# A change to a kernel

A Trainium2 kernel in raw Bass. Each change is traced through the code before it is run; then its result is given, and at the end why.

## The inputs

From the reference program:

~~~python
kernel_name = 'mk_gnn_ffn_d4_gnn_r8_0a086c'
~~~

The reference program's inputs, by name, type and shape:

~~~text
x: float32 [2500, 256]
src: int32 [42500]
dst: int32 [42500]
edge_attr_64: float32 [42500, 64]
L0_gnn_We: float32 [64, 256]
L0_gnn_be: float32 [256]
L0_gnn_W: float32 [256, 256]
L0_gnn_b: float32 [256]
L0_gnn_gamma: float32 [256]
L0_gnn_beta: float32 [256]
L0_ffn_Wr: float32 [256, 8]
L0_ffn_br: float32 [8]
L0_ffn_W1: float32 [8, 256, 256]
L0_ffn_b1: float32 [8, 256]
L0_ffn_g1: float32 [8, 256]
L0_ffn_be1: float32 [8, 256]
L0_ffn_m1: float32 [8, 256]
L0_ffn_v1: float32 [8, 256]
L0_ffn_W2: float32 [8, 256, 256]
L0_ffn_b2: float32 [8, 256]
L0_ffn_g2: float32 [8, 256]
L0_ffn_be2: float32 [8, 256]
L0_ffn_m2: float32 [8, 256]
L0_ffn_v2: float32 [8, 256]
L0_ffn_Wo: float32 [8, 256, 256]
L0_ffn_bo: float32 [8, 256]
L1_gnn_W: float32 [256, 256]
L1_ffn_router_w1: float32 [256, 128]
L1_ffn_router_b1: float32 [128]
L1_ffn_router_w2: float32 [128, 6]
L1_ffn_router_b2: float32 [6]
L1_ffn_expert_w1: float32 [6, 256, 256]
L1_ffn_expert_b1: float32 [6, 256]
L1_ffn_expert_w2: float32 [6, 256, 256]
L1_ffn_expert_b2: float32 [6, 256]
L1_ffn_expert_w3: float32 [6, 256, 256]
L1_ffn_expert_b3: float32 [6, 256]
L2_gnn_W1: float32 [256, 256]
L2_gnn_b1: float32 [256]
L2_gnn_W2: float32 [256, 256]
L2_gnn_att_src: float32 [256]
L2_gnn_att_dst: float32 [256]
L2_gnn_b2: float32 [256]
L2_ffn_W_gat: float32 [256, 16]
L2_ffn_att_src: float32 [4, 4]
L2_ffn_att_dst: float32 [4, 4]
L2_ffn_b_gat: float32 [16]
L2_ffn_ln_gamma: float32 [16]
L2_ffn_ln_beta: float32 [16]
L2_ffn_W1: float32 [4, 256, 512]
L2_ffn_b1: float32 [4, 512]
L2_ffn_W2: float32 [4, 512, 256]
L2_ffn_b2: float32 [4, 256]
L2_ffn_edge_index: int32 [2, 131072]
L3_gnn_W: float32 [256, 256]
L3_ffn_router_w: float32 [8, 256]
L3_ffn_w1: float32 [8, 256, 256]
L3_ffn_b1: float32 [8, 256]
L3_ffn_w2: float32 [8, 256, 256]
L3_ffn_b2: float32 [8, 256]
~~~

## The kernel

This version passes the check below. Parts that the changes do not touch are left out, as marked.

~~~python
from contextlib import ExitStack, contextmanager
import concourse.bass as bass
from concourse import mybir
F32 = mybir.dt.float32
I32 = mybir.dt.int32
ALU = mybir.AluOpType
ACT = mybir.ActivationFunctionType
AX = mybir.AxisListType.X
ds = bass.ds
N, D = 2500, 256
P, T = 125, 20
E1, K1 = 42500, 340
E2, K2, P2 = 131072, 1024, 128
ED = 64
CH = 500
NC = N // CH
HALF = N // 2
JH = T // 2
PAIRS = N * N
BIG = 1e30
# ... lines 21 to 26 left out
GR = 4
SUPER = 4
# ... lines 29 to 32 left out
def build(nc, a, out):
    ctx = ExitStack()
    with ctx:
        def sb(name, shape, dt=F32):
            return ctx.enter_context(nc.sbuf_tensor(name, shape, dt))
        def dram(name, shape, dt=F32):
            return nc.dram_tensor(name, shape, dt, kind="Internal").ap()
# ... lines 40 to 43 left out
        def sem(name):
            if name.startswith(ACROSS):
                if name not in sems:
                    sems[name] = ctx.enter_context(nc.semaphore(name))
                return sems[name]
            names = sems.setdefault(here[0], [])
            if name not in names:
                names.append(name)
            return local[names.index(name)]
        X = sb("X", [P, T, D])
        Y = sb("Y", [P, 5280])
        XT = sb("XT", [128, 2, N])
        ROWS = sb("ROWS", [128, 8, N])
        WORK = sb("WORK", [128, 10240])
        IDENT = sb("IDENT", [128, 128])
# ... lines 59 to 67 left out
        TMP = [sb(f"TMP{i}", [P, T, 8]) for i in range(3)]
# ... lines 69 to 75 left out
        COLS = sb("COLS", [128, 6, 16])
        BO = sb("BO", [8, D])
        PS = ctx.enter_context(nc.psum_tensor("PS", [128, 8, 512], F32))
# ... lines 79 to 83 left out
        pairs1 = dram("pairs1", [PAIRS + 128 * SUPER, 1])
        pairs2 = [dram(f"pairs2_{c}", [PAIRS + 128 * SUPER, 1]) for c in range(2)]
        SPARES = sb("SPARES", [128, SUPER])
        def rows_of(table):
            return table[0:PAIRS, :].rearrange("(t p n) o -> t p (n o)", p=P, n=N)
        def blocks_of(table):
            return table[0:PAIRS, :].rearrange("(t p q m) o -> q p t (m o)", p=P, q=T, m=P)
# ... lines 91 to 98 left out
        def hold(eng, name, value):
            eng.wait_ge(sem(name), value)
            if not isinstance(value, int):
                eng.sem_inc(sem(f"tick_{eng.engine.value}"), 1)
        class Steps:
            def __init__(self, eng, name):
                self.eng, self.name, self.base, self.k = eng, name, 0, 0
            def go(self, ins):
                ins.then_inc(sem(self.name), 1)
                self.k += 1
            def wait(self, but=0):
                hold(self.eng, self.name, self.base + (self.k - but))
            def step(self, ins):
                self.go(ins)
                self.wait()
            @contextmanager
            def loop(self, count, each):
                start = self.base + self.k
                with self.eng.Fori(0, count) as i:
                    self.base, self.k = i * each + start, 0
                    yield i
                    assert self.k == each, (self.k, each)
                self.base, self.k = start + count * each, 0
        def stage_end(eng):
            n = ends[eng.engine.value] = ends.get(eng.engine.value, 0) + 1
            here[0] = n
            eng.drain().then_inc(sem("stage_done"), 1)
            if eng.engine.value == "SP":
                eng.wait_ge(sem("stage_done"), 4 * n)
                eng.sem_clear(range(local[0].num, local[-1].num + 1)).then_inc(sem("stage_go"), 1)
            eng.wait_ge(sem("stage_go"), n)
            eng.drain()
        LOADED = 32
        LANES = (slice(0, 112), slice(112, P))
        def spread(sp, name, dst, src):
            for lanes in LANES:
                sp.dma_start(dst[lanes], src[lanes], allow_slow_non_contiguous=True).then_inc(sem(name), 16)
        class Loads:
            def __init__(self, sp, name):
                self.sp, self.name, self.n = sp, name, 0
            def spread(self, dst, src):
                spread(self.sp, self.name, dst, src)
                self.n += LOADED
            def __call__(self, dst, src):
                self.sp.dma_start(dst, src, allow_slow_non_contiguous=True).then_inc(sem(self.name), 16)
                self.n += 16
            def wait(self):
                self.sp.wait_ge(sem(self.name), self.n)
        def flat(t, a0, *shape):
            n = 1
            for s in shape:
                n *= s
            v = t[:, a0:a0 + n]
            if len(shape) == 2:
                v = v.rearrange("p (a b) -> p a b", b=shape[1])
            if len(shape) == 3:
                v = v.rearrange("p (a b c) -> p a b c", b=shape[1], c=shape[2])
            return v
# ... lines 157 to 159 left out
        T_W = flat(WORK, 9728, 2, 256)
        def turn_dve(dve, s, put, evac=None):
# ... lines 162 to 167 left out
            def round_out(i):
                for u in range(TU if evac else 0):
                    hold(dve, s + "_prod", i * TU + (u + TU + 1))
                    evac(i * TU + u, PS[0:P, TU + u, :]).then_inc(sem(s + "_out"), 1)
# ... lines 172 to 195 left out
        def turn_act(act, s, nb, bs, cols=0, keep=True, evac=None):
# ... lines 197 to 199 left out
            with act.Fori(0, T // TU) as i:
# ... lines 201 to 209 left out
                for u in range(TU if evac else 0):
                    hold(act, s + "_prod", i * TU + (u + TU + 1))
                    evac(i * TU + u, PS[0:P, TU + u, :]).then_inc(sem(s + "_out"), 1)
# ... lines 213 to 251 left out
        def setup_sp(sp):
            load = Loads(sp, "setup_loaded")
# ... lines 254 to 269 left out
            load.wait()
# ... lines 271 to 273 left out
            sp.wait_ge(sem("t0_stored"), LOADED)
# ... lines 275 to 330 left out
        def edges_sp(sp):
            sp.dma_start(WE[0:ED], a["L0_gnn_We"]).then_inc(sem("we_loaded"), 16)
            def group(g, u):
                hold(sp, "edge_prod", g * GR + GR)
                sp.dma_start(EA_T[0:ED, u, :], a["edge_t"][:, ds(g * (GR * P), GR * P)]
                             if not isinstance(g, int) else a["edge_t"][:, 0:GR * P]).then_inc(sem(f"ea_loaded{u}"), 16)
            group(0, 0)
            for table in (pairs1, *pairs2):
                sp.dma_start(table[PAIRS:PAIRS + 128 * SUPER, :].rearrange("(p a) o -> p (a o)", p=64),
                             ZERO[0:64, 0:2 * SUPER]).then_inc(sem("zeroed1" if table is pairs1 else "zeroed2"), 16)
# ... lines 341 to 374 left out
        def step_keys(u, j):
            if j < GR - 1:
                at = slice(SUPER * j, SUPER * (j + 1))
                return COL2[:, u, at], CODE2[:, u, at], BEFORE2, 128
            return COLG[:, u, GR:2 * GR], CODE_P[:, u * GR:(u + 1) * GR], BEFORE1, P
        def edges_pe(pe):
# ... lines 381 to 388 left out
            def group(g, u):
# ... lines 390 to 394 left out
                for j in range(GR):
# ... lines 396 to 404 left out
                    keys, _, _, n = step_keys(u, j)
# ... lines 406 to 414 left out
        def edges_act(act):
            act.sem_inc(sem("msg_ready"), 2)
            act.sem_inc(sem("sum_kept"), 2)
            def group(g, u):
                for j in range(GR):
                    k, b, s = g * GR + j, j % 2, u * GR + j
                    hold(act, "edge_added", k + 2 * GR + 1)
                    act.activation(MSG[0:P, b, 0:D], PS[0:P, 2 + b, 0:D], ACT.Relu).then_inc(sem("msg_ready"), 1)
                    hold(act, "edge_sums", k + 1)
                    hold(act, "rows_in", k + 1)
                    act.activation(SUMMED[0:P, s, :], PS[0:P, 4 + b, 0:AGG], ACT.Copy).then_inc(sem("sum_kept"), 1)
            for_groups(act, group)
            stage_end(act)
        def edges_dve(dve):
# ... lines 429 to 437 left out
            def group(g, u):
                at = ds(g * GR, GR) if not isinstance(g, int) else slice(0, GR)
# ... lines 440 to 497 left out
        SLOTS = 2 * SUPER
# ... lines 499 to 504 left out
        def stage_pairs(pool, u, which, rows, idx, cnt, at, n):
            pool.tensor_copy(SLOT_IDX[0:rows, u, which, 0:n], idx[:, some(at, n)]).then_inc(sem("staged"), 1)
            pool.tensor_copy(SLOT_CNT[0:rows, u, which, 0:n], cnt[:, some(at, n)]).then_inc(sem("staged"), 1)
# ... lines 508 to 511 left out
        def edges_pool(pool):
            pool.sem_inc(sem("rows_in"), 8)
            pool.wait_ge(sem("t0_stored"), LOADED)
            pool.wait_ge(sem("zeroed"), 2 * (LOADED + 16))
            def gather(g, u):
                at = ds(g * GR, GR) if not isinstance(g, int) else slice(g * GR, g * GR + GR)
                hold(pool, "edge_added", g * GR + GR)
                pool.tensor_copy(GIDX[:, u * GR:(u + 1) * GR], SRCI[:, at]).then_inc(sem("gidx"), 1)
# ... lines 520 to 566 left out
        def gin_sp(sp):
            load = Loads(sp, "gin_loaded")
# ... lines 569 to 575 left out
            load.wait()
            stage_end(sp)
        def gin_dve(dve):
# ... lines 579 to 600 left out
            dve.tensor_tensor(COLS[:, 5, 0:2], COLS[:, 2, 0:2], COLS[:, 4, 0:2], ALU.subtract).then_inc(sem("gin_bn"), 1)
            IN = flat(WORK, 0, 2, 2, P)
            dve.wait_ge(sem("gin_relu"), 2)
            with dve.Fori(0, T // 2) as i:
                for u in range(2):
                    hold(dve, "gin_back", i * 2 + (u + 1))
                    dve.tensor_copy(IN[:, u], XT[:, :, ds((i * 2 + u) * P, P)]).then_inc(sem("gin_cut"), 1)
                for u in range(2):
                    hold(dve, "gin_back", i * 2 + (u + 3))
                    dve.tensor_tensor(X[:, ds(i * 2 + u, 1), :], X[:, ds(i * 2 + u, 1), :],
                                      PS[0:P, u, 0:D].unsqueeze(1), ALU.add).then_inc(sem("gin_added"), 1)
# ... lines 612 to 636 left out
        def gin_act(act):
# ... lines 638 to 647 left out
            for m in range(2):
                act.activation(XT[:, m, :], O0[:, m, :], ACT.Relu, bias=COLS[:, 5, m:m + 1],
                               scale=COLS[:, 3, m:m + 1]).then_inc(sem("gin_relu"), 1)
            stage_end(act)
        def pairs_pool(pool):
# ... lines 653 to 655 left out
            def both(i, u):
                at = i * SLOTS
# ... lines 658 to 760 left out
        def experts_act(act, s, E, M1, three, func, scaled=False):
# ... lines 762 to 765 left out
            def nonlinear(dst, src, layer, e, m, M):
                bias = ECOL[:, 2 * layer, ds(e * M + m, 1)]
                scale = ECOL[:, 2 * layer + 1, ds(e * M + m, 1)] if scaled else 1.0
# ... lines 769 to 801 left out
        ECOL = sb("ECOL", [128, 4, 16])
        def gate_bias_sp(sp, s, E, bias):
            sp.dma_start(T_W[0:E, 0, :], a[bias]).then_inc(sem(s + "_bo"), 16)
# ... lines 805 to 826 left out
        def exp_act(act, s, tag, dst, src, scale=1.0):
            act.wait_ge(sem(s + tag + "_in"), 1)
            act.activation(dst, src, ACT.Exp, scale=scale).then_inc(sem(s + tag + "_out"), 1)
# ... lines 830 to 860 left out
        def norm_sp(sp, s, w, wshape, more=()):
            load = Loads(sp, s + "_loaded")
            if w:
                load(T_W[:, :, 0:wshape], w)
            for dst, src in more:
                load(dst, src)
            load.wait()
            stage_end(sp)
# ... lines 869 to 898 left out
        def evac_to(act, dst):
            return lambda t, ps: act.activation(dst[:, ds(t, 1), :], ps[:, 0:dst.shape[-1]].unsqueeze(1), ACT.Copy)
# ... lines 901 to 909 left out
        Y256 = Y[:, 0:T * D].rearrange("p (t d) -> p t d", d=D)
# ... lines 911 to 922 left out
        def zero_banks(pe, banks, done=None):
            for b in banks:
                ins = pe.matmul(PS[0:P, b, :], ZEROS[0:1, 0:P], ZEROS[0:1, :], start=done is None,
                                stop=done is not None, skip_group_check=True)
            if done:
                ins.then_inc(sem(done), 1)
        def sums_of(j):
            return PS[0:P, j // 2, (j % 2) * D:(j % 2 + 1) * D]
        def gcn_pe(pe, s):
            pe.sem_inc(sem(s + "_rows_used"), 2)
            for h in range(2):
# ... lines 934 to 936 left out
                with pe.Fori(0, T // 2) as i:
                    for u in range(2):
                        hold(pe, f"{s}_at{u}", i * LOADED + (h * T // 2 + 1) * LOADED)
                        for j in range(JH):
                            ins = pe.matmul(sums_of(j), AT[0][u][0:P, j * P:(j + 1) * P],
                                            Y256[:, ds(i * 2 + u, 1), :], start=False, stop=False,
                                            skip_group_check=True)
# ... lines 944 to 1014 left out
        def l1f_norm_act(act):
# ... lines 1016 to 1018 left out
            for c in range(NC):
# ... lines 1020 to 1023 left out
                act.activation(LG[:, 4 * c:4 * c + 4, 0:6],
                               PS[0:P, 4 + c % 2, 0:32].rearrange("p (j e) -> p j e", e=8)[:, :, 0:6],
                               ACT.Copy).then_inc(sem("l1f_logits"), 1)
# ... lines 1027 to 1084 left out
        def blocks_sp(sp, s, tables):
            with sp.Fori(0, T // 2) as i:
                for u in range(2):
                    hold(sp, s + "_turned", i * 2 + (u + 1))
                    for c, table in enumerate(tables):
                        spread(sp, f"{s}_blocks{u}", flat(WORK, (2 * c + u) * N, T, P),
                               blocks_of(table)[ds(i * 2 + u, 1)].rearrange("q p t m -> p (q t) m"))
            stage_end(sp)
        def turn_blocks(pe, s, i, u, n_tables):
            hold(pe, f"{s}_blocks{u}", i * (LOADED * n_tables) + LOADED * n_tables)
            hold(pe, s + "_mask", i * 2 + (u + 1))
            for b in range(T):
                ins = turn_block(pe, u, b, n_tables)
            ins.then_inc(sem(s + "_turned"), 1)
        def turn_block(pe, u, b, n_tables):
            for c in range(n_tables):
                ins = pe.matmul(PS[0:P, b // 4, (b % 4) * P:(b % 4 + 1) * P],
                                flat(WORK, (2 * c + u) * N, T, P)[0:P, b, :], IDENT[0:P, 0:P],
                                start=c == 0, stop=c == n_tables - 1)
            return ins
        def mask_act(act, s, i, u, mask):
            hold(act, s + "_turned", i * 2 + (u + 3))
            hold(act, s + "_max", i * 2 + (u + 1))
# ... lines 1108 to 1127 stand in the diff
                for u in range(2):
                    hold(dve, s + "_mask", i * 2 + (u + 2))
# ... lines 1130 to 1136 stand in the diff
        def shifts_dve(dve, s, heads):
            st = Steps(dve, s + "_steps")
            src, dst, mx, r1, r2, own, src02, tmp = (g[:, :, 0:heads] for g in GAT)
# ... lines 1140 to 1142 left out
            st.go(dve.tensor_tensor(r1, dst, mx, ALU.subtract))
            st.go(dve.scalar_tensor_tensor(r2, dst, 0.2, mx, ALU.mult, ALU.subtract))
# ... lines 1145 to 1147 left out
            st.step(dve.tensor_tensor(tmp, tmp, mx, ALU.subtract))
# ... lines 1149 to 1159 left out
        def att_act(act, s, heads, parts, stage_values=None):
# ... lines 1161 to 1176 left out
        def att_dve(dve, s, heads, parts, n_tables, prob, after):
            st = Steps(dve, s + "_steps")
            dve.sem_inc(sem(s + "_prob"), 2 * heads)
# ... lines 1180 to 1207 left out
        def att_pe(pe, s, heads, parts, prob, banks, product, after=None):
            pe.sem_inc(sem(s + "_used"), 2 * heads)
# ... lines 1210 to 1236 left out
        def acc(out_, lhsT, rhs, pe):
            return pe.matmul(out_, lhsT, rhs, start=False, stop=False, skip_group_check=True)
# ... lines 1239 to 1329 left out
        def scores_dve(dve):
# ... lines 1331 to 1333 left out
            spread = lambda v: v.unsqueeze(3).to_broadcast([P, T, 4, 4])
# ... lines 1335 to 1349 left out
            st.step(dve.reciprocal(C20[3][:], C20[2][:]))
# ... lines 1351 to 1353 left out
            st.step(dve.tensor_reduce(LG[:, :, 0:4], HT16.rearrange("p t (h e) -> p t e h", e=4), AX, ALU.add))
# ... lines 1355 to 1357 left out
        def scores_act(act):
            act.wait_ge(sem("l2s_in"), 1)
            act.activation(C20[2][:], C20[1][:], ACT.Sqrt).then_inc(sem("l2s_out"), 1)
            top2_act(act, "l2s")
# ... lines 1362 to 1537 stand in the diff
                act.activation(*max_row(n), ACT.Copy).then_inc(sem("l3r_kept0"), 1)
            stage_end(act)
        def l3_rows_dve(dve):
            for n in range(1, H * NC, 2):
# ... lines 1542 to 1645 stand in the diff
            st = stats_dve(dve, "l3f")
            turn_dve(dve, "l3f", put_norm(dve))
            st.step(dve.tensor_tensor(Y256, X[:], over_last(MEAN[:], D), ALU.subtract))
            st.step(dve.tensor_tensor(Y256, Y256, over_last(RSTD[:], D), ALU.mult))
            st.step(dve.tensor_tensor(X[:], X[:], Y256, ALU.add))
# ... lines 1651 to 1654 left out
        def l3f_norm_act(act):
            stats_act(act, "l3f")
            turn_act(act, "l3f", 2, 128, 8, evac=evac_to(act, LG[:]))
            exp_act(act, "l3f", "_sm", TMP[1][:], TMP[0][:])
            stage_end(act)
        def idle(*engines):
            for eng in engines:
                stage_end(eng)
        w256 = lambda name: a[name].rearrange("(k p) n -> p k n", p=128)
        block = ctx.enter_context(nc.Block())
        @block.sync
        def _(sp):
# ... lines 1667 to 1673 left out
            norm_sp(sp, "l1n", w256("L1_gnn_W"), D)
            sp.wait_ge(sem("pairs_added"), 16 * K1)
            table_sp(sp, "l1g", [pairs1])
            l1f_norm_sp(sp)
            experts_sp(sp, "l1e", 6, 2, ("L1_ffn_expert_w1", "L1_ffn_expert_w2", "L1_ffn_expert_w3"))
            gate_bias_sp(sp, "l1e", 6, "L1_ffn_expert_b3")
            norm_sp(sp, "l2n", w256("L2_gnn_W1"), D, [(ROW[:, 0, :], bcast(a["L2_gnn_b1"], P))])
            table_sp(sp, "l2a", [pairs1])
# ... lines 1682 to 1688 stand in the diff
            l2f_norm_sp(sp)
            idle(sp)
            for c in range(2):
                sp.wait_ge(sem(f"pairs2_added{c}"), 16 * K2 // 2)
            blocks_sp(sp, "l2h", pairs2)
            idle(sp)
            idle(sp)
            att_sp(sp, "l2j", 4, HALVES, pairs2)
            idle(sp)
# ... lines 1698 to 1707 left out
            sp.wait_ge(sem("stored"), LOADED)
        @block.gpsimd
        def _(pool):
# ... lines 1711 to 1715 left out
        def _(act):
# ... lines 1717 to 1725 left out
            idle(act)
            l1f_norm_act(act)
            experts_act(act, "l1e", 6, 2, True, ACT.Relu)
            gate_bias_act(act, "l1e", 6)
            gcn_norm_act(act, "l2n")
# ... lines 1731 to 1743 stand in the diff
            scores_act(act)
# ... lines 1745 to 1751 stand in the diff
            experts_act(act, "l3e", 8, 2, False, ACT.Gelu)
            gate_bias_act(act, "l3e", 8)
        @block.vector
        def _(dve):
# ... lines 1756 to 1765 left out
            experts_dve(dve, "l1e", 6)
            gate_bias_dve(dve, "l1e", 6)
            gcn_norm_dve(dve, "l2n", 1, 2)
# ... lines 1769 to 1781 stand in the diff
            scores_dve(dve)
            experts_dve(dve, "l2e", 4)
# ... lines 1784 to 1792 left out
        def _(pe):
# ... lines 1794 to 1837 left out
    before = np.arange(128)
# ... lines 1839 to 1854 left out
~~~

## The check

Each version is built for the chip and then run in the instruction-level simulator with its race detector on. The run must end, and the outputs must be finite and agree with the reference within bounds. A version can fail by a data race, a semaphore race, a deadlock, NaN or inf, wrong values, a read of memory that it has not written, or a refusal by the build. The simulator fills memory that was never written with NaN and refuses most reads of bytes that still belong to an earlier tile. The race detector takes semaphore waits and drains, with what follows from them, as order. Queue order serves between TensorE's matmuls and transposes, except in the row-tile case below; on another engine it does not order a compute instruction's write after an earlier compute instruction's read, whatever the distance. It also counts as data races, when nothing orders them, two engines on one PSUM bank and 32-partition quadrant, reads included; two matmuls from different row tiles of one tiling mode into one bank and quadrant; and two Pool instructions in which different Q7 cores both read or both write the same 16 partitions, the cores being counted from each operand's start partition. A wait on an engine's compute instruction covers its earlier compute instructions. Most reads of SBUF or PSUM bytes last written under another tensor's name are refused, padding included.

## Change 1, to the kernel above

~~~diff
--- before.py
+++ after.py
@@ -1108,20 +1108,49 @@
             act.activation(mask, PS[0:P, 0:5, 0:CH], ACT.Relu, bias=CONST[0:P, 0:1],
                            scale=-BIG).then_inc(sem(s + "_mask"), 1)
         MASK = [ROWS[0:P, r, :].rearrange("p (c n) -> p c n", n=CH) for r in (4, 6)]
-        MXS = sb("MXS", [P, 40])
+        MXS = sb("MXS", [P, 80])
+        MASK_B = [ROWS[0:P, r, 0:N // 2].bitcast(mybir.dt.bfloat16).rearrange("p (c n) -> p c n", n=CH) for r in (4, 6)]
+        mask_t = dram("mask_t", [T, P, N], mybir.dt.bfloat16)
+        def l2m_sp(sp):
+            def keep(n, i, u):
+                hold(sp, "l2m_mask", n + 2)
+                spread(sp, f"l2m_kept{u}", mask_t[ds(n, 1)].rearrange("t p n -> p (t n)")
+                       if not isinstance(n, int) else mask_t[n], MASK_B[u].rearrange("p c n -> p (c n)"))
+            def load(n, u):
+                hold(sp, "l2m_turned", n + 1)
+                spread(sp, f"l2m_blocks{u}", flat(WORK, u * N, T, P),
+                       blocks_of(pairs1)[ds(n, 1) if not isinstance(n, int) else slice(n, n + 1)]
+                       .rearrange("q p t m -> p (q t) m"))
+            load(0, 0)
+            with sp.Fori(0, T // 2 - 1) as i:
+                load(i * 2 + 1, 1)
+                keep(i * 2, i, 0)
+                load(i * 2 + 2, 0)
+                keep(i * 2 + 1, i, 1)
+            load(T - 1, 1)
+            keep(T - 2, 0, 0)
+            keep(T - 1, 0, 1)
+            for u in range(2):
+                sp.wait_ge(sem(f"l2m_kept{u}"), LOADED * (T // 2 + 1))
+            stage_end(sp)
         def nbmax_pe(pe, s, n_tables):
             pe.sem_inc(sem(s + "_turned"), 2)
             with pe.Fori(0, T // 2) as i:
                 for u in range(2):
                     turn_blocks(pe, s, i, u, n_tables)
             stage_end(pe)
-        def nbmax_act(act, s):
+        def nbmax_act(act, s, masks):
             act.sem_inc(sem(s + "_mask"), 1)
+            if s == "l2m":
+                for u in range(2):
+                    act.sem_inc(sem(f"l2m_kept{u}"), LOADED)
             with act.Fori(0, T // 2) as i:
                 for u in range(2):
-                    mask_act(act, s, i, u, MASK[u])
+                    if s == "l2m":
+                        hold(act, f"l2m_kept{u}", i * LOADED + LOADED)
+                    mask_act(act, s, i, u, masks[u])
             stage_end(act)
-        def nbmax_dve(dve, s, heads):
+        def nbmax_dve(dve, s, heads, masks):
             st = Steps(dve, s + "_steps")
             dve.sem_inc(sem(s + "_max"), 2)
             with st.loop(T // 2, 2 * heads) as i:
@@ -1130,7 +1159,7 @@
                     hold(dve, s + "_max", i * 2 + (u + 2))
                     for h in range(heads):
                         st.step(dve.tensor_tensor_reduce(ROWS[0:P, 5, :], ROWS[0:P, h, :],
-                                                         MASK[u].rearrange("p c n -> p (c n)"), 1.0, -BIG, ALU.subtract, ALU.max, MXS[:, h:h + 1]))
+                                                         masks[u].rearrange("p c n -> p (c n)"), 1.0, -BIG, ALU.subtract, ALU.max, MXS[:, h:h + 1]))
                     dve.tensor_copy(GAT[2][:, ds(i * 2 + u, 1), 0:heads], MXS[:, 0:heads].unsqueeze(1)
                                     ).then_inc(sem(s + "_max"), 1)
             stage_end(dve)
@@ -1362,176 +1391,119 @@
             stage_end(act)
         H, DH = 8, 32
         BF16 = mybir.dt.bfloat16
-        HI, MID, LO = 0, 1, 2
-        SOURCE_PARTS = ((HI, MID, HI), (MID, LO, HI))
-        TARGET_PARTS = ((HI, HI, MID), (MID, HI, LO))
-        MOVES = [sum(v.count(q) for v in TARGET_PARTS) + 4 * sum(v.count(q) for v in SOURCE_PARTS)
-                 for q in (HI, MID, LO)]
-        KR = 3 * DH
-        VW = DH + 1
-        V33 = Y[:, 0:T * H * VW].rearrange("p (t h e) -> p t h e", h=H, e=VW)
-        TARGET = [ROWS[:, 4 * m:4 * m + 4, :].rearrange("p a b -> p (a b)").bitcast(BF16)
-                  .rearrange("p (h n) -> p h n", h=H) for m in range(2)]
-        PART = flat(WORK, 2048, 6000).bitcast(BF16).rearrange("p (q h n) -> p q h n", q=3, h=H)[0:DH]
-        SOURCE = [flat(WORK, 7500 + 1000 * u, 1000).bitcast(BF16).rearrange("p (m h n) -> p m h n", m=2, h=H)
-                  for u in range(2)]
-        MASK3 = (flat(WORK, 5000, NC, CH)[0:P], XT[0:P, 0, :].rearrange("p (c n) -> p c n", n=CH))
+        G4 = H // 2
+        HT = ROWS[:, 0:2, :]
+        NEG_ROW = ROWS[:, 2, :].bitcast(BF16).rearrange("p (m n) -> p m n", m=2)
+        ONES_B, NIDENT_B, IDENT_B = (ROWS[:, 3, 64 * q:64 * q + 64].bitcast(BF16) for q in range(3))
+        ONES_32 = ROWS[0:P, 3, 192:192 + DH]
+        MASK_IN = [flat(WORK, u * (N // 2), N // 2).bitcast(BF16) for u in range(4)]
         MX3 = G
-        source_tiles = dram("source_tiles", [T, KR, 2, H * P], BF16)
-        NEGS = sb("NEGS", [P, KR + T * H * 3], BF16)
-        NEG = [NEGS[:, KR:].rearrange("p (t h q) -> p t h q", h=H, q=3)[:, :, :, q] for q in range(3)]
-        IDENT_B = flat(WORK, 0, 64)[0:P].bitcast(BF16)
+        NEGS = sb("NEGS", [P, 96 + T * H * 3], BF16)
+        NEG = [NEGS[:, 96:].rearrange("p (t h q) -> p t h q", h=H, q=3)[:, :, :, q] for q in range(3)]
+        def group(g, n=DH):
+            return slice(DH * g, DH * g + n)
         def l3_norm_sp(sp):
-            load = Loads(sp, "l3g_loaded")
-            load(T_W, w256("L3_gnn_Wt"))
-            for q in (HI, MID, LO):
-                sp.sem_inc(sem(f"l3g_moved{q}"), 16 * MOVES[q])
-            with sp.Fori(0, NC) as c:
-                for q in (HI, MID, LO):
-                    hold(sp, "l3g_part", c * 6 + (2 * q + 8))
-                    for m in range(2):
-                        for b in range(3):
-                            rows = slice(DH * b, DH * b + DH)
-                            if TARGET_PARTS[m][b] == q:
-                                sp.dma_start(TARGET[m][rows, :, ds(c * CH, CH)], PART[:, q, :, :]
-                                             ).then_inc(sem(f"l3g_moved{q}"), 16)
-                            for j in range(4 if SOURCE_PARTS[m][b] == q else 0):
-                                sp.dma_start(source_tiles[ds(c * 4 + j, 1), rows, m, :].rearrange("t r n -> r (t n)")
-                                             .rearrange("r (h n) -> r h n", h=H), PART[:, q, :, j * P:(j + 1) * P]
-                                             ).then_inc(sem(f"l3g_moved{q}"), 16)
-            for q in (HI, MID, LO):
-                sp.wait_ge(sem(f"l3g_moved{q}"), 16 * MOVES[q] * (NC + 1))
-            stage_end(sp)
+            norm_sp(sp, "l3g", w256("L3_gnn_Wt"), D)
         def l3_norm_dve(dve):
             dve.wait_ge(sem("l3g_loaded"), 16)
             st = stats_dve(dve, "l3g")
-            st.step(dve.memset(V33[:, :, :, DH:VW], 1.0))
+            st.go(dve.memset(ONES_B, 1.0))
+            st.go(dve.memset(ONES_32, 1.0))
+            st.go(dve.memset(NEGS[:, 0:96], 0.0))
+            st.go(dve.tensor_copy(IDENT_B, IDENT[:]))
+            st.step(dve.tensor_scalar(NIDENT_B, IDENT[:], -1.0, None, ALU.mult))
             turn_dve(dve, "l3g", put_norm(dve))
-            with dve.Fori(0, NC) as c:
-                for q in (HI, MID):
-                    for g in range(2):
-                        hold(dve, "l3g_part", c * 6 + (2 * q + g + 7))
-                        dve.tensor_tensor(PS[0:DH, 4 * g:4 * g + 4, 0:CH], PS[0:DH, 4 * g:4 * g + 4, 0:CH],
-                                          PART[:, q, 4 * g:4 * g + 4, :], ALU.subtract).then_inc(sem("l3g_rest"), 1)
             stage_end(dve)
         def l3_norm_pe(pe):
             pe.wait_ge(sem("l3g_loaded"), 16)
             turn_pe(pe, "l3g", 2, 128, D)
             pe.wait_ge(sem("l3g_out"), TU + T)
-            with pe.Fori(0, NC) as c:
-                for h in range(H):
-                    if h % 4 == 0:
-                        hold(pe, "l3g_part", c * 6 + (5 + h // 4))
-                    for k in range(2):
-                        ins = pe.matmul(PS[0:DH, h, 0:CH], T_W[:, k, h * DH:(h + 1) * DH],
-                                        XT[:, k, ds(c * CH, CH)], start=k == 0, stop=k == 1)
-                    if h % 4 == 3:
-                        ins.then_inc(sem("l3g_hp"), 1)
+            for n in range(2 * NC):
+                m, c = n // NC, n % NC
+                if n >= 8:
+                    pe.wait_ge(sem("l3g_h"), n - 7)
+                for k in range(2):
+                    ins = pe.matmul(PS[:, n % 8, 0:CH], T_W[:, k, m * 128:(m + 1) * 128],
+                                    XT[:, k, c * CH:(c + 1) * CH], start=k == 0, stop=k == 1)
+                ins.then_inc(sem("l3g_hp"), 1)
             stage_end(pe)
         def l3_norm_act(act):
             stats_act(act, "l3g")
-            turn_act(act, "l3g", 2, 128, D,
-                     evac=lambda t, ps: act.activation(V33[:, ds(t, 1), :, 0:DH].rearrange("p t h e -> p (t h) e"),
-                                                       ps[:, 0:D].rearrange("p (h e) -> p h e", e=DH), ACT.Copy))
-            act.sem_inc(sem("l3g_part"), 6)
-            with act.Fori(0, NC) as c:
-                for q in (HI, MID, LO):
-                    hold(act, f"l3g_moved{q}", c * (16 * MOVES[q]) + 16 * MOVES[q])
-                    for g in range(2):
-                        if q == HI:
-                            hold(act, "l3g_hp", c * 2 + (g + 1))
-                        else:
-                            hold(act, "l3g_rest", c * 4 + (2 * q + g - 1))
-                        act.activation(PART[:, q, 4 * g:4 * g + 4, :], PS[0:DH, 4 * g:4 * g + 4, 0:CH], ACT.Copy
-                                       ).then_inc(sem("l3g_part"), 1)
+            turn_act(act, "l3g", 2, 128, D, evac=evac_to(act, Y256))
+            for n in range(2 * NC):
+                act.wait_ge(sem("l3g_hp"), n + 1)
+                act.activation(HT[:, n // NC, n % NC * CH:(n % NC + 1) * CH], PS[:, n % 8, 0:CH], ACT.Copy
+                               ).then_inc(sem("l3g_h"), 1)
             stage_end(act)
-        def source_load(sp, s, t, u):
-            sp.dma_start(SOURCE[u][0:KR].rearrange("p m h n -> p (m h n)"),
-                         source_tiles[ds(t, 1)].rearrange("t r m n -> r (t m n)")).then_inc(sem(f"{s}_source{u}"), 16)
+        def scores3(pe, m, t, c, banks, last):
+            for g in range(G4):
+                ins = pe.matmul(PS[0:P, banks[g], 0:CH], HT[group(g), m, t * P:(t + 1) * P],
+                                HT[group(g), m, c * CH:(c + 1) * CH], start=True, stop=last)
+            return ins
         def l3_max_sp(sp):
-            with sp.Fori(0, T // 2) as i:
-                for u in range(2):
-                    hold(sp, "l3m_turned", i * 2 + (u + 1))
-                    spread(sp, f"l3m_blocks{u}", flat(WORK, u * N, T, P),
-                           blocks_of(pairs1)[ds(i * 2 + u, 1)].rearrange("q p t m -> p (q t) m"))
-                    hold(sp, "l3m_max", i * 2 + (u + 1))
-                    source_load(sp, "l3m", i * 2 + u, u)
+            for t in range(T):
+                if t >= 4:
+                    sp.wait_ge(sem("l3m_s"), 2 * NC * (t - 3))
+                spread(sp, f"l3m_mask{t % 4}", MASK_IN[t % 4], mask_t[t])
             stage_end(sp)
         def l3_max_pe(pe):
-            pe.sem_inc(sem("l3m_turned"), 2)
-            turn_blocks(pe, "l3m", 0, 0, 1)
-            def tile(i, u, last=False):
-                hold(pe, f"l3m_source{u}", i * 16 + 16)
-                for r in range(H * NC):
-                    if r == 0 and not last:
-                        hold(pe, f"l3m_blocks{1 - u}", (i + u) * LOADED + LOADED)
-                        hold(pe, "l3m_mask", i * 2 + (u + 2))
-                    if r < T and not last:
-                        turned = turn_block(pe, 1 - u, r, 1)
-                        if r == T - 1:
-                            turned.then_inc(sem("l3m_turned"), 1)
-                    h, c = r // NC, r % NC
-                    hold(pe, "l3m_read", i * (2 * H * NC) + (u * H * NC + r + (1 if r else 3)))
-                    for m in range(2):
-                        ins = pe.matmul(PS[0:P, 5 + r % 3, 0:CH], SOURCE[u][0:KR, m, h, :],
-                                        TARGET[m][0:KR, h, c * CH:(c + 1) * CH], start=m == 0, stop=m == 1)
-                    ins.then_inc(sem("l3m_s"), 1)
-            with pe.Fori(0, T // 2 - 1) as i:
-                tile(i, 0)
-                tile(i, 1)
-            tile(T // 2 - 1, 0)
-            tile(T // 2 - 1, 1, last=True)
+            for n in range(T * 2 * NC):
+                t, m, c = n // (2 * NC), n // NC % 2, n % NC
+                banks = [G4 * (n % 2) + g for g in range(G4)]
+                if n >= 2:
+                    pe.wait_ge(sem("l3m_read"), n - 1)
+                scores3(pe, m, t, c, banks, False)
+                if m == 0 and c == 0:
+                    pe.wait_ge(sem(f"l3m_mask{t % 4}"), LOADED * (t // 4 + 1))
+                for g in range(G4):
+                    ins = pe.matmul(PS[0:P, banks[g], 0:CH], NIDENT_B[0:P, 0:P],
+                                    MASK_IN[t % 4][0:P, c * CH:(c + 1) * CH], start=False, stop=True)
+                ins.then_inc(sem("l3m_s"), 1)
             stage_end(pe)
-        def l3_max_act(act):
-            act.sem_inc(sem("l3m_mask"), 1)
-            with act.Fori(0, T // 2) as i:
-                for u in range(2):
-                    mask_act(act, "l3m", i, u, MASK3[u])
-            stage_end(act)
         def l3_max_dve(dve):
-            dve.sem_inc(sem("l3m_max"), 2)
-            dve.sem_inc(sem("l3m_read"), 3)
-            with dve.Fori(0, T // 2) as i:
-                for u in range(2):
-                    hold(dve, "l3m_mask", i * 2 + (u + 2))
-                    hold(dve, "l3m_max", i * 2 + (u + 2))
-                    for r in range(H * NC):
-                        g = i * (2 * H * NC) + (u * H * NC + r)
-                        hold(dve, "l3m_s", g + 1)
-                        dve.tensor_tensor_reduce(PS[0:P, 5 + r % 3, 0:CH], PS[0:P, 5 + r % 3, 0:CH],
-                                                 MASK3[u][:, r % NC, :], 1.0, -BIG, ALU.subtract, ALU.max,
-                                                 MXS[:, r:r + 1]).then_inc(sem("l3m_read"), 1)
-                    hold(dve, "l3m_read", i * (2 * H * NC) + ((u + 1) * H * NC + 3))
-                    dve.tensor_reduce(MX3[:, ds(i * 2 + u, 1), :].rearrange("p t h -> p (t h)"),
-                                      MXS[:].rearrange("p (h c) -> p h c", c=NC), AX, ALU.max
-                                      ).then_inc(sem("l3m_max"), 1)
+            def tile_max(t):
+                dve.wait_ge(sem("l3m_read"), 2 * NC * (t + 1))
+                for m in range(2):
+                    at = H * NC * (t % 2) + m * G4 * NC
+                    ins = dve.tensor_reduce(MX3[:, t, m * G4:m * G4 + G4], MXS[:, at:at + G4 * NC]
+                                            .rearrange("p (c g) -> p g c", g=G4), AX, ALU.max)
+                ins.then_inc(sem("l3m_max"), 1)
+            for n in range(T * 2 * NC):
+                t, m, c = n // (2 * NC), n // NC % 2, n % NC
+                dve.wait_ge(sem("l3m_s"), n + 1)
+                if m == 0 and c == 0 and t >= 2:
+                    dve.wait_ge(sem("l3m_max"), t - 1)
+                b, at = G4 * (n % 2), H * NC * (t % 2) + (m * NC + c) * G4
+                dve.tensor_reduce(MXS[:, at:at + G4], PS[0:P, b:b + G4, 0:CH], AX, ALU.max
+                                  ).then_inc(sem("l3m_read"), 1)
+                if m == 0 and c == 0 and t:
+                    tile_max(t - 1)
+            tile_max(T - 1)
             st = Steps(dve, "l3m_steps")
-            dve.wait_ge(sem("l3m_max"), 2 + T)
+            dve.wait_ge(sem("l3m_max"), T)
             st.step(dve.tensor_scalar(TMP[0][:], MX3[:], -BIG / 2, -1.0, ALU.is_gt, ALU.mult))
             st.step(dve.tensor_tensor(TMP[1][:], MX3[:], TMP[0][:], ALU.mult))
             for q in range(3):
                 st.step(dve.tensor_copy(NEG[q], TMP[1][:]))
                 if q < 2:
                     st.step(dve.tensor_tensor(TMP[1][:], TMP[1][:], NEG[q], ALU.subtract))
-            for u in range(2):
-                st.go(dve.memset(SOURCE[u][KR:KR + 3, :, :, :], 1.0))
-            st.go(dve.memset(NEGS[:, 0:KR], 0.0))
-            st.go(dve.tensor_copy(IDENT_B, IDENT[0:P, :]))
-            st.step(dve.memset(VPAD, 0.0))
             stage_end(dve)
         def l3_rows_pe(pe):
             for n in range(H * NC):
                 h, c = n // NC, n % NC
+                skip = DH * (h % G4)
                 if n >= 8:
                     pe.wait_ge(sem(f"l3r_kept{n % 2}"), (n - 8) // 2 + 1)
                 for j in range(4):
-                    at = ((c * 4 + j) * H + h) * 3
-                    ins = pe.matmul(PS[0:KR + 3, n % 8, j * P:(j + 1) * P], NEGS[:, at:at + KR + 3], IDENT_B[:, 0:P],
-                                    start=True, stop=True)
+                    at = 96 + ((c * 4 + j) * H + h) * 3
+                    ins = pe.matmul(PS[0:skip + 3, n % 8, j * P:(j + 1) * P], NEGS[:, at - skip:at + 3],
+                                    IDENT_B[0:P, 0:P], start=True, stop=True)
                 ins.then_inc(sem("l3r_spread"), 1)
             stage_end(pe)
         def max_row(n):
-            return (TARGET[0][KR:KR + 3, n // NC, n % NC * CH:(n % NC + 1) * CH], PS[KR:KR + 3, n % 8, 0:CH])
+            h, c = n // NC, n % NC
+            rows = group(h % G4, 3)
+            return NEG_ROW[rows, h // G4, c * CH:(c + 1) * CH], PS[rows, n % 8, 0:CH]
         def l3_rows_act(act):
             for n in range(0, H * NC, 2):
                 act.wait_ge(sem("l3r_spread"), n + 1)
@@ -1542,104 +1514,97 @@
                 dve.wait_ge(sem("l3r_spread"), n + 1)
                 dve.tensor_copy(*max_row(n)).then_inc(sem("l3r_kept1"), 1)
             stage_end(dve)
-        GH = 3
-        VPAD = flat(WORK, 5000, 2 * H, GH * VW)[0:P]
-        A3 = [flat(WORK, u * CH, CH)[0:P] for u in range(2)]
-        E3 = [flat(WORK, 1000 + r * CH, CH)[0:P] for r in range(4)]
-        P3 = [flat(WORK, 3000 + r * CH, CH)[0:P] for r in range(4)]
-        SUMS3 = XT[0:GH * VW, 0, 0:3 * CH].rearrange("p (g n) -> p g n", g=3)
-        O3 = XT[0:P, 1, 0:4 * H * DH].rearrange("p (j e) -> p j e", e=DH)
+        E3 = [flat(WORK, q * 2 * CH, 2, CH)[0:P] for q in range(8)]
+        A3 = [flat(WORK, 8000 + u * CH, CH) for u in range(4)]
+        R3, O3 = XT[:, 0, 0:CH], XT[:, 0, CH:2 * CH]
+        SUM_BANK, ONE_BANK = 6, 7
+        def unit(n):
+            k, t = n // T, n % T
+            return k // NC, k % NC, t
+        def pair_banks(q):
+            return 2 * (q % 3)
         def l3_att_sp(sp):
-            with sp.Fori(0, NC) as c:
-                with sp.Fori(0, T // 2) as i:
-                    for u in range(2):
-                        n = c * T + i * 2 + u
-                        hold(sp, "l3a_prob", n * H + H)
-                        spread(sp, f"l3a_at{u}", A3[u], rows_of(pairs1)[ds(i * 2 + u, 1), :, ds(c * CH, CH)]
-                               .rearrange("t p n -> p (t n)"))
-                        source_load(sp, "l3a", i * 2 + u, u)
+            for n in range(2 * NC * T):
+                m, c, t = unit(n)
+                if n >= 4:
+                    sp.wait_ge(sem("l3a_prob"), 2 * (n - 3))
+                spread(sp, f"l3a_at{n % 4}", A3[n % 4],
+                       rows_of(pairs1)[t:t + 1, :, c * CH:(c + 1) * CH].rearrange("t p n -> p (t n)"))
             stage_end(sp)
         def l3_att_pe(pe):
-            pe.sem_inc(sem("l3a_used"), 2 * H)
-            with pe.Fori(0, NC) as c:
-                hold(pe, "l3a_taken", c + 1)
-                zero_banks(pe, range(3))
-                with pe.Fori(0, T // 4) as i:
-                    def scores(u, h):
-                        n = c * T + i * 4 + u
-                        if h == 0:
-                            hold(pe, f"l3a_source{u % 2}", c * (16 * T // 2) + i * 32 + (16 * (u // 2) + 16))
-                        hold(pe, "l3a_exp", n * H + (h + 1))
-                        for m in range(2):
-                            rows = slice(0, KR + 3 if m == 0 else KR)
-                            ins = pe.matmul(PS[0:P, 3 + h % 4, 0:CH], SOURCE[u % 2][rows, m, h, :],
-                                            TARGET[m][rows, h, ds(c * CH, CH)], start=m == 0, stop=m == 1)
-                        ins.then_inc(sem("l3a_s"), 1)
-                    def values(u, h):
-                        n = c * T + i * 4 + u
-                        if h == 0:
-                            hold(pe, "l3a_pad", n + 1)
-                        hold(pe, "l3a_prob", n * H + (h + 1 + 2 * H))
-                        acc(PS[0:GH * VW, h // GH, 0:CH], VPAD[:, (u % 2) * H + h, :], P3[h % 4], pe
-                            ).then_inc(sem("l3a_used"), 1)
-                    for k in range(4 * H + 3):
-                        if k < 4 * H:
-                            scores(k // H, k % H)
-                        if k >= 3:
-                            values((k - 3) // H, (k - 3) % H)
-                zero_banks(pe, range(3), "l3a_chunk")
-                hold(pe, "l3a_sums", c + 1)
+            def scores(n):
+                m, c, t = unit(n)
+                if n:
+                    pe.wait_ge(sem("l3a_exp"), 2 * n - 1)
+                banks = [pair_banks(2 * n + g // 2) + g % 2 for g in range(G4)]
+                scores3(pe, m, t, c, banks, False)
+                for g in range(G4):
+                    ins = pe.matmul(PS[0:P, banks[g], 0:CH], ONES_B[group(g, 3), 0:P],
+                                    NEG_ROW[group(g, 3), m, c * CH:(c + 1) * CH], start=False, stop=True)
+                ins.then_inc(sem("l3a_s"), 1)
+            def values(n):
+                m, c, t = unit(n)
+                pe.wait_ge(sem("l3a_prob"), 2 * n + 2)
+                for bank in (SUM_BANK, ONE_BANK):
+                    for g in range(G4):
+                        lhsT = Y256[:, t, m * 128 + DH * g:m * 128 + DH * g + DH] if bank == SUM_BANK else ONES_32
+                        ins = pe.matmul(PS[group(g), bank, 0:CH], lhsT, E3[(2 * n + g // 2) % 8][:, g % 2, :],
+                                        start=t == 0, stop=t == T - 1, skip_group_check=True)
+                ins.then_inc(sem("l3a_used"), 1)
+            def back(k):
+                pe.wait_ge(sem("l3a_o"), k + 1)
                 for j in range(4):
-                    for g in range(3):
-                        ins = pe.transpose(PS[0:P, j, g * GH * VW:(g + 1) * GH * VW],
-                                           SUMS3[:, g, j * P:(j + 1) * P], IDENT[0:GH * VW, 0:GH * VW])
+                    ins = pe.transpose(PS[0:P, ONE_BANK, j * 128:(j + 1) * 128], O3[:, j * P:(j + 1) * P], IDENT[:])
                 ins.then_inc(sem("l3a_back"), 1)
+            units = 2 * NC * T
+            for n in range(units):
+                scores(n)
+                if n >= T and n % T == 2:
+                    back(n // T - 1)
+                    pe.wait_ge(sem("l3a_taken"), n // T)
+                if n >= 2:
+                    values(n - 2)
+            values(units - 2)
+            values(units - 1)
+            back(2 * NC - 1)
             stage_end(pe)
         def l3_att_act(act):
-            act.sem_inc(sem("l3a_exp"), 4)
-            with act.Fori(0, NC) as c:
-                with act.Fori(0, T // 2) as i:
-                    for u in range(2):
-                        n = c * T + i * 2 + u
-                        hold(act, "l3a_used", n * H + H)
-                        for r in range(GH):
-                            heads = slice(u * H + r, (u + 1) * H, GH)
-                            ins = act.activation(VPAD[:, heads, r * VW:(r + 1) * VW],
-                                                 V33[:, ds(i * 2 + u, 1), r:H:GH, :].rearrange("p t h e -> p (t h) e"),
-                                                 ACT.Copy)
-                        ins.then_inc(sem("l3a_pad"), 1)
-                        for h in range(H):
-                            hold(act, "l3a_s", n * H + (h + 1))
-                            hold(act, "l3a_prob", n * H + (h + 13))
-                            act.activation(E3[h % 4], PS[0:P, 3 + h % 4, 0:CH], ACT.Exp, scale=float(DH) ** -0.5
-                                           ).then_inc(sem("l3a_exp"), 1)
-                hold(act, "l3a_chunk", c + 1)
-                act.activation(SUMS3, PS[0:GH * VW, 0:3, 0:CH], ACT.Copy).then_inc(sem("l3a_sums"), 1)
+            for n in range(2 * NC * T):
+                act.wait_ge(sem("l3a_s"), n + 1)
+                if n >= 4:
+                    act.wait_ge(sem("l3a_used"), n - 3)
+                for q in (2 * n, 2 * n + 1):
+                    b = pair_banks(q)
+                    act.activation(E3[q % 8], PS[0:P, b:b + 2, 0:CH], ACT.Exp, scale=float(DH) ** -0.5
+                                   ).then_inc(sem("l3a_exp"), 1)
             stage_end(act)
         def l3_att_dve(dve):
-            dve.sem_inc(sem("l3a_prob"), 2 * H)
-            dve.sem_inc(sem("l3a_taken"), 1)
             st = Steps(dve, "l3a_steps")
-            with st.loop(NC, 4) as c:
-                with dve.Fori(0, T // 2) as i:
-                    for u in range(2):
-                        n = c * T + i * 2 + u
-                        hold(dve, f"l3a_at{u}", c * (LOADED * T // 2) + i * LOADED + LOADED)
-                        for h in range(H):
-                            hold(dve, "l3a_exp", n * H + (h + 5))
-                            hold(dve, "l3a_used", n * H + (h + 2 * H - 3))
-                            dve.scalar_tensor_tensor(P3[h % 4], E3[h % 4], 1.0, A3[u], ALU.min, ALU.mult
-                                                     ).then_inc(sem("l3a_prob"), 1)
-                hold(dve, "l3a_back", c + 1)
-                ps = PS[0:P, 0:4, 0:H * VW].rearrange("p j (h e) -> p j h e", e=VW)
-                st.step(dve.tensor_scalar(TMP[0][:, 0:4, :], ps[:, :, :, DH], 1e-30, None, ALU.max))
-                st.step(dve.reciprocal(TMP[0][:, 4:8, :], TMP[0][:, 0:4, :]))
-                O3v = O3.rearrange("p (j h) e -> p j h e", h=H)
-                st.step(dve.tensor_tensor(O3v, ps[:, :, :, 0:DH],
-                                          TMP[0][:, 4:8, :].unsqueeze(3).to_broadcast([P, 4, H, DH]), ALU.mult))
-                dve.sem_inc(sem("l3a_taken"), 1)
-                st.step(dve.tensor_tensor(X[:, ds(c * 4, 4), :], X[:, ds(c * 4, 4), :],
-                                          O3.rearrange("p (j h) e -> p j (h e)", h=H), ALU.add))
+            def divide(k):
+                dve.wait_ge(sem("l3a_used"), T * (k + 1))
+                st.step(dve.tensor_scalar(R3, PS[:, ONE_BANK, 0:CH], 1e-30, None, ALU.max))
+                st.step(dve.reciprocal(R3, R3))
+                dve.tensor_tensor(O3, PS[:, SUM_BANK, 0:CH], R3, ALU.mult).then_inc(sem("l3a_o"), 1)
+            def add(k):
+                m, c, _ = unit(k * T)
+                dve.wait_ge(sem("l3a_back"), k + 1)
+                x = X[:, 4 * c:4 * c + 4, m * 128:(m + 1) * 128]
+                dve.tensor_tensor(x, x, PS[0:P, ONE_BANK, :].rearrange("p (j e) -> p j e", e=128), ALU.add
+                                  ).then_inc(sem("l3a_taken"), 1)
+            for n in range(2 * NC * T):
+                k, t = n // T, n % T
+                dve.wait_ge(sem(f"l3a_at{n % 4}"), LOADED * (n // 4 + 1))
+                for q in (2 * n, 2 * n + 1):
+                    dve.wait_ge(sem("l3a_exp"), q + 1)
+                    dve.scalar_tensor_tensor(E3[q % 8], E3[q % 8], 1.0,
+                                             A3[n % 4][0:P].unsqueeze(1).to_broadcast([P, 2, CH]), ALU.min, ALU.mult
+                                             ).then_inc(sem("l3a_prob"), 1)
+                if k and t == 1:
+                    divide(k - 1)
+                if k and t == 2:
+                    add(k - 1)
+            divide(2 * NC - 1)
+            add(2 * NC - 1)
             stage_end(dve)
         def l3f_norm_dve(dve):
             dve.wait_ge(sem("l3f_loaded"), 16 * 2)
@@ -1682,7 +1647,7 @@
             norm_sp(sp, "l2b", w256("L2_gnn_W2"), D, [(ROW[:, 0, :], bcast(a["L2_gnn_att_src"], P)),
                                                       (ROW[:, 1, :], bcast(a["L2_gnn_att_dst"], P))])
             idle(sp)
-            blocks_sp(sp, "l2m", [pairs1])
+            l2m_sp(sp)
             idle(sp)
             norm_sp(sp, "l2q", None, 0, [(ROW[:, 1, :], bcast(a["L2_gnn_b2"], P))])
             att_sp(sp, "l2c", 1, THIRDS, [pairs1])
@@ -1731,13 +1696,13 @@
             idle(act)
             l2b_act(act)
             rows_act(act, "l2r", columns(0, 1, 0))
-            nbmax_act(act, "l2m")
+            nbmax_act(act, "l2m", MASK_B)
             shifts_act(act, "l2q", 1)
             rows_act(act, "l2q", shift_rows(1))
             att_act(act, "l2c", 1, THIRDS)
             l2f_norm_act(act)
             rows_act(act, "l2g", columns(0, 4, 0))
-            nbmax_act(act, "l2h")
+            nbmax_act(act, "l2h", MASK)
             shifts_act(act, "l2i", 4)
             rows_act(act, "l2i", shift_rows(4))
             att_act(act, "l2j", 4, HALVES, l2j_values(act))
@@ -1745,7 +1710,7 @@
             experts_act(act, "l2e", 4, 4, False, ACT.Gelu)
             gate_bias_act(act, "l2e", 4)
             l3_norm_act(act)
-            l3_max_act(act)
+            idle(act)
             l3_rows_act(act)
             l3_att_act(act)
             l3f_norm_act(act)
@@ -1769,13 +1734,13 @@
             l2a_dve(dve)
             l2b_dve(dve)
             idle(dve)
-            nbmax_dve(dve, "l2m", 1)
+            nbmax_dve(dve, "l2m", 1, MASK_B)
             shifts_dve(dve, "l2q", 1)
             idle(dve)
             att_dve(dve, "l2c", 1, THIRDS, 1, PROB1, l2c_after(dve))
             l2f_norm_dve(dve)
             idle(dve)
-            nbmax_dve(dve, "l2h", 4)
+            nbmax_dve(dve, "l2h", 4, MASK)
             shifts_dve(dve, "l2i", 4)
             idle(dve)
             att_dve(dve, "l2j", 4, HALVES, 2, PROB4, l2f_after(dve))
~~~

### Trace

1. Hunks in order.
 - `MXS` grows from 40 to 80 columns. `MASK_B` (bf16 views of ROWS rows 4 and 6) and the DRAM tensor `mask_t` are new.
 - `l2m_sp` replaces `blocks_sp` in l2m, with semaphores `l2m_kept0/1`. `nbmax_act` and `nbmax_dve` take `masks`.
 - The l3 layout is new: `HT` (ROWS 0:2), `NEG_ROW` (row 2), constants in row 3, `MASK_IN` in WORK, and a 96-column pad in `NEGS`.
 - l3g: `norm_sp`, five constant writes, 10 matmul pairs over banks 0-7, `Y256` as values.
 - l3m: unrolled, four banks per unit, masks loaded from `mask_t`. ACT idles.
 - l3r: rows land at 32g..32g+3.
 - l3a: 200 units, score pairs in banks 0-5, sums in 6 and 7, `back`/`divide`/`add` per 20 units.
 - Call sites: l2m and l2h pass masks.

2. l2m loads. PE starts `_turned` at 2. `load(n)` holds turned n+1, so turn n-2 is done and its WORK half is free. Trips: load(0) needs 1, load(1) needs 2, load(2) needs 3 (turn 0), load(19) needs 20 (turn 17). SP order is load 1, keep 0, load 2, keep 1. keep(0) needs mask 2, which is the initial 1 plus mask 0. Mask 0 needs only turn 0, fed by load(0). The loop ends with load(18), keep(17), then load(19), keep(18), keep(19). No cycle appears.

3. l2m mask reuse. Could ACT overwrite `MASK_B[u]` while the DMA reads it? ACT adds 32 to each kept semaphore, and trip i holds `i * LOADED + LOADED`. At i=1 that is 64, so both DMAs of the earlier keep have landed. keep(n) is issued only after mask n, itself behind keep(n-2), so only one keep per semaphore is in flight. ACT's own 32 precede the first mask and hence the first DMA. SP's final wait is 32*11=352 = 32+10*32, so `mask_t` is complete before the stage ends and before the clear.

4. bf16 mask. The row slice `0:N // 2` is 1250 words = 2500 bf16, viewed as 5x500. Row 5 remains the fp32 scratch, apart from rows 4 and 6. The value is 0 or 1e30 rounded to bf16, finite. In l2m the maximum starts at -BIG, so a masked entry gives about -1e30 either way. The shift lines that test it are partly left out. DVE converts stream elements, so mixing bf16 and fp32 inputs is legal.

5. l3g constants. Row 3: 0:64, 64:128 and 128:192 words hold 128 bf16 each; 192:224 is `ONES_32`. Four `go` calls and a `step` wait for all. All later readers are in later stages. None of the printed writes after this reaches row 3: `HT` is rows 0-1 and `NEG_ROW` is row 2 (2500 words = 2x2500 bf16).

6. l3g matmuls. n=8 waits `l3g_h` 1, bank 0 evacuated; n=9 waits 2. ACT reads a bank only after its hp increment, while PE writes others. The opening wait `TU + T` still stands before the banks are reused. `HT` partition 32g+e of half m is head 4m+g, matching T_W column m*128+32g+e. `Y256` is filled per tile by `evac_to`, in place of V33.

7. l3m masks. t=4 waits s 10, tile 0's units all finished; t=19 waits 160, tile 15. PE waits 32*(t//4+1) on mask{t%4}, and the next load of that slot is behind s of this tile. `MASK_IN` takes 5000 words of WORK, nothing else living there in this stage.

8. l3m banks. Unit n writes 4*(n%2)+g. n=2 waits read 1, n=199 waits 198, so the banks of n-2 are read. Could two row tiles meet in one bank? Score g has K=32 at row tile 32g, always bank ≡ g mod 4. Then `NIDENT_B` with K=125 adds into the same bank. That is a full-height tile, another tiling mode and overlapping every row group; the check counts different row tiles of one mode. The Trainium skill says MATMULs start and complete in program order. This does not match the collision named, though it is the least familiar pairing here.
 First matmul starts, second accumulates over the same 125x500 elements, so has_written is set. Result is score - mask.

9. l3m reductions. `MXS` halves are 40*(t%2), (m*5+c)*4+g inside. `tile_max(t)` waits read 10(t+1) and views "(c g) -> g c" as 4x5. Tile t>=2 waits max t-1, i.e. tile_max(t-2). Only the second reduce increments, and it covers the first. The final wait T=20 matches 20 increments. `NEG` steps are serial.

10. l3r. h=3, c=0, j=0: at=96+9=105, skip=96, columns 9:108, output partitions 0:99, and rows 96:99 hold the three parts. For h=0 it is 3 partitions. The smallest start is 96+0-0, or 96+3-32=67, within the zeroed pad. Everything read is written: the pad by memset, the rest by the three copies over all t, h. Bank reuse: n=8 waits kept0 1, n=9 kept1 1. ACT and DVE take opposite parity banks.

11. l3a scores. Pair q uses banks 2*(q%3), +1. scores(n) writes pairs 2n and 2n+1, which reuse 2n-3 and 2n-2; the wait 2n-1 means q up to 2n-2 is read. ACT may still be in 2n-1, whose banks are those of 2n+2. n=1: pair 3 puts row tile 64 into bank 0, earlier row tile 0. Is that ordered? Yes: `l3a_s` of unit 0, ACT's read, `l3a_exp` >= 1, then PE. The `ONES_B` matmul uses the same row tile g and bank as its score.

12. l3a E3 and A3. ACT unit n waits used n-3, so values(n-4) read slots q-8. DVE rewrites in place after exp q+1; PE waits prob 2n+2. A3 is refilled after prob 2(n-3). A3 reaches word 10000, over T_W's start at 9728, but before this stage T_W is last read in l3g. E3 ends at 8000.

13. l3a values. Four column tiles per bank with K=125, each in its own quadrant, so the skill's zero region (bank x written quadrants) keeps their starts apart. start at t==0 only; scores go to other banks.

14. l3a turnover at n=20..22. PE: scores 20, values 18, scores 21, values 19, scores 22, back(0). DVE after unit 21: divide(0) waits used 20, met by values 19. back(0) waits o 1; `add(0)` follows DVE's unit 22, needing scores 22 (already issued) and ACT's used 19. PE waits taken 1, then values(20). No cycle. values(20) cannot touch banks 6/7 before DVE is finished. O3 in divide(1) comes after add(0) waited on back. R3's next write is behind PE's wait on o. At the end used reaches 200 and o, back 10.

15. Shapes in `back`: O3 slice [128,125] with IDENT 128x128 gives [125,128], four of them fill 512 columns. `x` is [125,4,128], with one PSUM operand. divide reads 128 partitions, all written by four groups of 32.

16. Names and space. Both nbmax callers pass masks. The l3a stage uses 12 local semaphores against 18 before, the four `tick_` ones counted. SBUF grows by 160 bytes per partition; the total cannot be formed from what is printed. Whether left-out lines reuse names such as `HT` is not visible.

17. Weighing. No printed line yields a race, stall or wrong index. The riskiest new access is the full-height mask matmul onto a row-tiled score in one bank, closed by the differing tiling mode and in-order matmuls. Next is the DMA read of `MASK_B`, closed by `hold(act, f"l2m_kept{u}", i * LOADED + LOADED)`. The forecast is a pass.

Verdict before the run: it passes the check (chance of passing: 80 in 100).

### Result

The version passed the check. It also gave the right result on a Trainium2 chip.

## Why change 1 passed

A near version produced NaN or inf:

~~~text
NonfiniteError: mask_t has 280000 nan elements, 100%
~~~

From that version to this one:

~~~diff
--- before.py
+++ after.py
@@ -1115,6 +1115,6 @@
             def keep(n, i, u):
                 hold(sp, "l2m_mask", n + 2)
-                spread(sp, f"l2m_kept{u}", MASK_B[u].rearrange("p c n -> p (c n)"),
-                       mask_t[ds(n, 1)].rearrange("t p n -> p (t n)") if not isinstance(n, int) else mask_t[n])
+                spread(sp, f"l2m_kept{u}", mask_t[ds(n, 1)].rearrange("t p n -> p (t n)")
+                       if not isinstance(n, int) else mask_t[n], MASK_B[u].rearrange("p c n -> p (c n)"))
             def load(n, u):
                 hold(sp, "l2m_turned", n + 1)
~~~

The easiest place to break is the hand-off of the mask through DRAM. `mask_t` is new, l3m reads it by `spread(sp, f"l3m_mask{t % 4}", MASK_IN[t % 4], mask_t[t])`, and its only printed writer is `keep`. The helper is `def spread(sp, name, dst, src)`, so `mask_t[...]` must come first and `MASK_B[u]` second, as here.

The near version had the two swapped. Each `keep` then read `mask_t`, which nothing had written, into `MASK_B`. Its message says `mask_t has 280000 nan elements, 100%`. The first slice of `LANES` has 112 partitions, and 112 × 2500 = 280000, so this is likely the first DMA of a `keep`. The deciding rule comes from the code (the argument order of `spread`) and the check's NaN fill.

Order holds too. `hold(sp, "l2m_mask", n + 2)` puts the store after ACT's mask n. `hold(act, f"l2m_kept{u}", i * LOADED + LOADED)` keeps ACT off that buffer until the earlier store has landed. SP waits for 32 × 11 = 352 on each kept semaphore before the stage ends, so l3m reads finished rows.

The full-height mask matmul over row-tiled scores also passed the simulator, and the chip's result was right.

The trace in hindsight. Step 3 decided it for the mask hand-off: it closed the reuse and the completion. It took the direction for granted ("while the DMA reads it") and never checked the operands against `spread`'s `dst, src`.

Step 10 is false at "The smallest start is 96+0-0, or 96+3-32=67": h=3 starts at 105-96=9, still inside the zeroed pad. Step 1 is false where it counts the 96-column pad in `NEGS` as new: the old `KR = 3 * DH` was already 96 columns, so `NEGS` keeps its size and step 16's 160 bytes, all from `MXS`, stands.

Step 8's tiling-mode argument was partly inference; the passing result settles it for this kernel. Steps 4 and 16 left unseen shift lines and name reuse open; neither did harm.

To carry over. When a change adds a DRAM buffer between two stages, match each copy's arguments to the helper's `dst, src` order and confirm that a write precedes the first read, before checking the semaphores around it.
